# A change to a kernel

A Trainium2 kernel in raw Bass. Each change is traced through the code before it is run; then its result is given, and at the end why.

## The inputs

From the reference program:

~~~python
kernel_name = 'mk_conv_seq_d2_conv_nhwc192_r4_365d18'
~~~

The reference program's inputs, by name, type and shape:

~~~text
x: float32 [32, 56, 56, 48]
L0_conv_norm1_w: float32 [48]
L0_conv_norm1_b: float32 [48]
L0_conv_qkv_w: float32 [48, 144]
L0_conv_qkv_b: float32 [144]
L0_conv_proj_w: float32 [48, 48]
L0_conv_proj_b: float32 [48]
L0_conv_rpb_table: float32 [169, 6]
L0_conv_norm2_w: float32 [48]
L0_conv_norm2_b: float32 [48]
L0_conv_fc1_w: float32 [48, 192]
L0_conv_fc1_b: float32 [192]
L0_conv_fc2_w: float32 [192, 48]
L0_conv_fc2_b: float32 [48]
L1_conv_ln1_g: float32 [48]
L1_conv_ln1_b: float32 [48]
L1_conv_ln2_g: float32 [48]
L1_conv_ln2_b: float32 [48]
L1_conv_w_qkv_w: float32 [48, 144]
L1_conv_w_qkv_b: float32 [144]
L1_conv_w_proj_w: float32 [48, 48]
L1_conv_w_proj_b: float32 [48]
L1_conv_w_rel: float32 [169, 6]
L1_conv_s_qkv_w: float32 [48, 144]
L1_conv_s_qkv_b: float32 [144]
L1_conv_s_proj_w: float32 [48, 48]
L1_conv_s_proj_b: float32 [48]
L1_conv_s_rel: float32 [169, 6]
L1_conv_mlp_w1: float32 [48, 192]
L1_conv_mlp_b1: float32 [192]
L1_conv_mlp_w2: float32 [192, 48]
L1_conv_mlp_b2: float32 [48]
L1_conv_rel_index: int32 [49, 49]
~~~

## The kernel

This version passes the check below. Parts that the changes do not touch are left out, as marked.

~~~python
from contextlib import ExitStack
import numpy as np
import concourse.bass as bass
from concourse import mybir
B, H, W, C = 32, 56, 56, 48
HEADS, WIN, SHIFT = 6, 7, 3
D = C // HEADS
N = WIN * WIN
HID = 4 * C
REL = (2 * WIN - 1) ** 2
EPS = 1e-5
HI = 64
R = HI + C
M2 = HI + N
PAIRS = B // 2
G = H // WIN
STEPS = PAIRS * G
TOK = WIN * W
P = W // WIN
HN = HEADS * N
IMG = H * W
TP, TK = 98, 4
NPH = 3
UN = 8
XB = 8
HP = HEADS // 2
HC = HP * D
J = P // 2
HT = TOK // 2
RQ = 128
WN = HP * N
SW = WN + 1
MXC = 4 * 2 * HP
# ... lines 34 to 46 left out
    def before(self, n):
        return isinstance(self.u, int) and self.t == 0 and UN * self.u + self.c < n
    def mod(self, of):
        return self.c % of
def build(nc, A, out):
# ... lines 52 to 54 left out
    with ctx:
        def sb(name, shape, dt=fp32):
            return ctx.enter_context(nc.sbuf_tensor(name, shape, dt))
        def sem(name):
            return ctx.enter_context(nc.semaphore(name))
# ... lines 60 to 80 left out
        ident = sb("ident", [128, 128])
        center = sb("center", [R, 128])
        ones = sb("ones", [R, 128])
        headmask = sb("headmask", [RQ, HP])
        minus = sb("minus", [128, 1])
        eps = sb("eps", [R, 1])
        kcol = sb("kcol", [128, 2])
# ... lines 88 to 93 stand in the diff
        wp = sb("wp", [RQ, NPH, HI])
        w1 = sb("w1", [R, NPH, HID])
        w2ab = sb("w2ab", [128, NPH, HI])
        w2c = sb("w2c", [128, NPH, HI])
        GA1, BE1, GA2, BE2, BQ, BK, BV, BP, B2 = range(9)
        cols = sb("cols", [128, NPH, 9])
        b1c = sb("b1c", [128, NPH, 2])
        BASE = (0, 6, 7)
        bias = sb("bias", [128, 13, 2, 2, SW], fp32r)
        KT = sb("KT", [RQ, 4, J, 2, N])
# ... lines 104 to 111 stand in the diff
            tm = tmp("tm", [TP, 4, 2, TK * C])
            tz = tmp("tz", [TP, 4, TK, 128])
            cm = tmp("cm", [R, 4, TOK])
# ... lines 115 to 122 left out
            wvr = tmp("wvr", [R, NPH, C])
            wvh = tmp("wvh", [R, NPH, HI])
        xin = sb("xin", [R, XB, TOK])
        sq1 = sb("sq1", [R, 2, HT])
# ... lines 127 to 135 stand in the diff
        oT = sb("oT", [RQ, 2, J, N])
        x1 = sb("x1", [R, 2, WIN, W])
        sq2 = sb("sq2", [R, 2, HT])
        va2 = sb("va2", [R, 2, HT])
        rs2 = sb("rs2", [R, TOK])
        xn2 = sb("xn2", [R, TOK])
        hAB = sb("hAB", [128, 2, TOK])
        hC = sb("hC", [128, 2, HT])
        xout = sb("xout", [R, 2, TOK])
        pS = ctx.enter_context(nc.psum_tensor("pS", [128, 4, 512], fp32))
        pA = ctx.enter_context(nc.psum_tensor("pA", [128, 2, 512], fp32))
# ... lines 147 to 153 stand in the diff
        const_in = sem("const_in")
        par_in = sem("par_in")
        idx_in = sem("idx_in")
        onehot = sem("onehot")
        tab_mm = sem("tab_mm")
        set_up = sem("set_up")
        bias_mm = sem("bias_mm")
        scaled = sem("scaled")
        fold_mm = sem("fold_mm")
        fold = sem("fold")
        tm_in = [sem(f"tm_in{b}") for b in range(4)]
        tz_done, tr_done, cm_done = sem("tz_done"), sem("tr_done"), sem("cm_done")
        cm_out = [sem(f"cm_out{b}") for b in range(4)]
        cm_in = [sem(f"cm_in{b}") for b in range(4)]
        tr2_done, to_done = sem("tr2_done"), sem("to_done")
        to_out = [sem(f"to_out{b}") for b in range(4)]
        xin_in = [sem(f"xin_in{b}") for b in range(XB)]
        out_st = [sem(f"out_st{b}") for b in range(2)]
        ctr1_mm, sq1_done, var1_mm, va1_done, rs1_done, xn1_done = (
            sem(n) for n in ("ctr1_mm", "sq1_done", "var1_mm", "va1_done", "rs1_done", "xn1_done"))
# ... lines 174 to 184 stand in the diff
        fc1_mm, gelu_done = sem("fc1_mm"), sem("gelu_done")
        fc2_mm, x2_done = sem("fc2_mm"), sem("x2_done")
# ... lines 187 to 192 left out
        for t, ph in enumerate(PH):
# ... lines 194 to 206 left out
            for j, v in ((GA1, ph["g1"]), (BE1, ph["b1"]), (GA2, ph["g2"]), (BE2, ph["b2"]),
                         (BP, ph["bp"]), (B2, ph["c2"])):
                par += col(t, j, A[v])
            for k, j in enumerate((BQ, BK, BV)):
                par += headcol(t, j, bqkv, k * C)
            par.append((tab[:, t, 0, :], A[ph["table"]][0:128, :]))
# ... lines 213 to 219 stand in the diff
        def flat(tile):
            ap = tile[:]
            n = 1
            for d in ap.shape[1:]:
                n *= d
# ... lines 225 to 231 stand in the diff
                iteration(*(Step(0, (i + k) % STEPS, (i + k) // STEPS) if 0 <= i + k < NPH * STEPS else None
                            for k in ahead))
            for i in range(-1, begin):
                peeled(i)
            for t in range(NPH):
# ... lines 237 to 243 stand in the diff
            s = PH[j.t]["shift"]
            pair, g = j.val(1, 0) // G, j.val(1, 0) % G
# ... lines 246 to 259 left out
        def gv(j, scale=1, add=0):
            return j.val(scale, add + j.t * STEPS * scale)
        @block.sync
        def _(sp):
            for to, of in consts:
                sp.dma_start(to, of).then_inc(const_in, 16)
            def load_x(j):
                b = j.mod(4)
                if not j.before(4):
                    sp.wait_ge(tz_done, j.val(1, -3))
# ... lines 270 to 285 left out
            sp.wait_ge(onehot, 1)
            load_index(1)
            for b in range(4):
                sp.wait_ge(cm_out[b], 16 * STEPS // 4)
            sp.wait_ge(set_up, 1)
            def load(j):
                b = j.mod(XB)
                if not j.before(XB):
                    sp.wait_ge(x1_done, gv(j, 1, 1 - XB))
                if j.t:
                    done = (j.val(1, 0) // G) * G + (G + (j.t - 1) * STEPS)
                    for k in range(2):
                        sp.wait_ge(out_st[k], done * 16)
                for part in range(2):
                    sp.dma_start(xin[:, b, mine(part)], piece(j.t, j, part)).then_inc(xin_in[b], 16)
            def store(j):
                t = j.t
                b = j.mod(2)
# ... lines 304 to 336 stand in the diff
            def load_cm(j):
                b = j.mod(4)
                if not j.before(4):
                    sp.wait_ge(tr2_done, j.val(1, -3))
# ... lines 341 to 347 left out
        @block.gpsimd
        def _(pool):
# ... lines 350 to 356 stand in the diff
                pool.dma_start(scratch[0][bass.ds(j.val(1, 0) // G, 1), :, bass.ds((j.val(1, 0) % G) * TOK, TOK)]
                               .rearrange("a r n -> (a r) n"), cm[:, b]).then_inc(cm_out[b], 16)
            for c in range(UN):
# ... lines 360 to 363 left out
            def by_head(to, of, half):
                x = strided(of[:, 2 * half, 0, 0:1], [[2 * N, 2], [0, HP], [1, 2 * N]])
                m = strided(headmask[:, 0:1], [[0, 2], [1, HP], [0, 2 * N]])
# ... lines 367 to 401 stand in the diff
            def square(j, mm, src, dst, done):
                act.wait_ge(mm, gv(j, 1, 1))
                act.activation(dst[:, :, :], src[0:R, :, 0:HT], ACT.Square).then_inc(done, 1)
            def inverse_std(j, mm, src, va, rstd, va_done, done):
                act.wait_ge(mm, gv(j, 1, 1))
                act.activation(va[:, :, :], src[0:R, :, 0:HT], ACT.Ln, bias=eps[:, 0:1], scale=1.0 / C ** 3)\
                   .then_inc(va_done, 1)
                act.wait_ge(va_done, gv(j, 1, 1))
                act.activation(rstd[:, :], flat(va), ACT.Exp, scale=-0.5).then_inc(done, 1)
            def exps(j, k, b):
# ... lines 412 to 424 stand in the diff
                act.wait_ge(fc1_mm, gv(j, 2, part + 1))
# ... lines 426 to 454 stand in the diff
            def store_tm(j):
                b = j.mod(4)
# ... lines 457 to 464 left out
            for b in range(4):
                act.wait_ge(to_out[b], 16 * STEPS // 4)
        @block.vector
        def _(dve):
            chained = [0]
            def chain(ins):
                chained[0] += 1
                ins.then_inc(fold, 1)
                dve.wait_ge(fold, chained[0])
            def spread_x(j):
# ... lines 475 to 480 left out
                dve.tensor_copy(dst, src).then_inc(tz_done, 1)
            def evac_cm(j):
# ... lines 483 to 486 left out
                src = strided(bank[j.mod(2)][0:R, 0:1], [[1, TP], [TP, TK]])
                dve.tensor_copy(strided(cm[:, b, 0:1], [[TK, TP], [1, TK]]), src).then_inc(cm_done, 1)
            dve.wait_ge(zeroed, 1)
# ... lines 490 to 493 left out
            with dve.Fori(1, STEPS // UN) as u:
                for c in range(UN):
# ... lines 496 to 508 stand in the diff
            def heads(ap):
                return strided(ap, [[SW, 2], [N, HP], [1, N]])
            tables = 0
            for k, (_, ts_) in enumerate(TABLES):
# ... lines 513 to 517 left out
                dve.tensor_scalar(oh_hi[:, :], idx_f[:, :], kcol[:, 1:2], None, ALU.is_equal).then_inc(onehot, 1)
                for t in ts_:
# ... lines 520 to 522 left out
                    for way in range(2):
                        for r in (0, HI):
                            src = strided(bank[3 * way + t][r:r + N, 0:1], [[HP, 2], [1, HP], [HEADS, N]])
                            chain(dve.tensor_copy(heads(whole[r:r + N, way, 0, 0, 0:1]), src))
                            for kind in range(1, kinds):
                                for hh in range(2):
                                    last = dve.tensor_tensor(
# ... lines 530 to 536 left out
                    for n, pair in enumerate(pairs):
                        for edge in range(2 if kinds > 1 else 1):
                            at = BASE[t] + (2 * n + edge)
                            for way in range(2):
                                kind = pair[way] + edge
                                dve.tensor_copy(bias[0:HI, at, :, way, :], high[0:HI, way, kind, :, :])
# ... lines 543 to 548 stand in the diff
                m = bank[6]
                o = 8 * t
                chain(dve.tensor_tensor(cols[:, t, BQ:BV + 1], cols[:, t, BQ:BV + 1], m[:, o:o + 3], ALU.add))
# ... lines 552 to 560 left out
            for t in range(NPH):
# ... lines 562 to 569 left out
                last = dve.tensor_copy(w1[:, t], m[0:R, 2 * HI + C:2 * HI + C + HID])
                if t < NPH - 1:
                    chain(last)
            last.then_inc(set_up, 1)
            for b in range(4):
                dve.wait_ge(cm_out[b], 16 * STEPS // 4)
            def maxima(j, k, c):
                if c:
                    dve.wait_ge(s2_mm, gv(c, 4, k + 1))
# ... lines 579 to 614 stand in the diff
            def normal1(j):
                t, s = j.t, PH[j.t]["shift"]
                dve.wait_ge(rs1_done, gv(j, 1, 1))
                def windows(p0, n, j0, c0, w):
                    src = [[WIN, n], [W, WIN], [1, w]]
# ... lines 620 to 629 left out
            def residual1(j):
                t, s = j.t, PH[j.t]["shift"]
                dve.wait_ge(proj_mm, gv(j, 1, 1))
                if not j.before(2):
                    dve.wait_ge(x2_done, gv(j, 1, -1))
# ... lines 635 to 646 left out
            def normal2(j):
                dve.wait_ge(rs2_done, gv(j, 1, 1))
                dve.tensor_tensor(xn2[:, :], x1[:, j.mod(2)].rearrange("p r c -> p (r c)"), rs2[:, :], ALU.mult)\
                   .then_inc(xn2_done, 1)
            def residual2(j):
                t = j.t
                b = j.mod(2)
                dve.wait_ge(fc2_mm, gv(j, 1, 1))
                if not j.before(2):
                    dve.wait_ge(out_st[b], j.uses(2) * 32 + t * 32 * STEPS // 2)
                dve.scalar_tensor_tensor(xout[:, b].rearrange("p (i n) -> p i n", i=2), pB[0:R, :, 0:HT],
# ... lines 658 to 690 stand in the diff
                dve.wait_ge(tr2_done, j.val(1, 1))
                if not j.before(4):
                    dve.wait_ge(to_out[b], 16 * j.uses(4))
                src = strided(bank[j.mod(2)][0:TP, 0:1], [[R, TK], [HI, 2], [1, C]])
                dst = strided(tm[:, b, 0, 0:1], [[C, TK], [TK * C, 2], [1, C]])
                dve.tensor_copy(dst, src).then_inc(to_done, 1)
# ... lines 697 to 702 left out
        def _(pe):
            mm = pe.matmul
            pe.wait_ge(const_in, 16 * len(consts))
            def transpose_x(j):
# ... lines 707 to 712 left out
                last.then_inc(tr_done, 1)
# ... lines 714 to 720 left out
            for k, (_, ts_) in enumerate(TABLES):
                pe.wait_ge(onehot, k + 1)
                for t in ts_:
# ... lines 724 to 731 left out
                    last.then_inc(tab_mm, 1)
            for t in range(NPH):
                o = 8 * t
                be1, be2 = cols[0:C, t, BE1:BE1 + 1], cols[0:C, t, BE2:BE2 + 1]
                for r in (0, HI):
# ... lines 737 to 739 left out
                    last = mm(bank[6][r:r + HI, o + 4:o + 5], w1[0:C, t, 128:HID], be2, start=True, stop=True)
                last.then_inc(bias_mm, 1)
            pe.wait_ge(scaled, 1)
            for t in range(NPH):
# ... lines 744 to 750 left out
                mm(m[0:R, 2 * HI + C:2 * HI + C + HID], center[:, 0:R], w1[:, t], start=True, stop=True)\
                    .then_inc(fold_mm, 1)
            def ready():
# ... lines 754 to 766 stand in the diff
                    pe.wait_ge(mx_done, gv(b, 4, k))
                elif d:
                    pe.wait_ge(exp_done, gv(d, 4, 4))
                elif c:
                    pe.wait_ge(mx_done, gv(c, 4, 4))
                def last_row(j):
                    return (j.val(1, 0) % G + 1) // G
                for q in range(4):
                    edge = 1 if q >= 2 and k == J - 1 else 0
                    if b and c and b.t == c.t:
                        at = BASE[b.t]
                        if PH[b.t]["shift"]:
                            at = 2 * last_row(b) + 4 * last_row(c) + (edge + at)
                            rows = strided(bias[:, bass.ds(at, 1), q % 2, 0, 0:1], [[1, 2 * SW]])
                        else:
                            rows = strided(bias[:, at, q % 2, 0, 0:1], [[1, 2 * SW]])
                        mm(pS[:, q, S1:S1 + 2 * SW], stackr[:, :], rows, start=True, stop=False)
                    else:
                        for way, j in enumerate((b, c)):
                            if j:
                                at = BASE[j.t]
                                if PH[j.t]["shift"]:
                                    at += edge + (2 + 2 * way) * last_row(j)
                                mm(pS[:, q, way * SW:way * SW + SW], stackr[:, :], bias[:, at, q % 2, way, :],
                                   start=(way == 0 or not b), stop=False)
            def scores1(j, k, c):
# ... lines 793 to 799 stand in the diff
            def scores2(j, k):
# ... lines 801 to 810 stand in the diff
                for k in range(J):
                    for h in range(HP):
                        for i in range(2):
# ... lines 814 to 820 stand in the diff
                    r = HI * i
                    for half in range(2):
                        last = mm(to[HI * half:HI * half + HI, i, 0:HT], center[r:r + C, r:r + HI],
                                  x[r:r + C, HT * half:HT * half + HT], start=True, stop=True)
                return last
            def summed(to, x):
                for half in range(2):
                    r = HI * half
                    for i in range(2):
# ... lines 830 to 847 stand in the diff
                ready()
                x = flat(xn1)
                for w, o in ((wk, HT), (wq, 0)):
# ... lines 851 to 864 stand in the diff
                        last = mm(pA[HI * i:HI * i + N, 0, C * w:C * (w + 1)], x, wv[:, t, i], start=True, stop=True)
                last.then_inc(v_mm, 1)
# ... lines 867 to 874 stand in the diff
                    for i in range(2):
                        rolled = strided(oT[r:r + 32 + HC, i, 0, 0:1], [[WIN, WIN], [N, J], [1, WIN]])
                        last = mm(pB[HI * i:HI * i + HI, wh, 0:HT], wp[r:r + 32 + HC, t], rolled,
                                  start=True, stop=True)
                last.then_inc(proj_mm, 1)
            def center2(j):
                pe.wait_ge(x1_done, gv(j, 1, 1))
                ready()
                centered(pB, x1[:, j.mod(2)].rearrange("p r c -> p (r c)")).then_inc(ctr2_mm, 1)
# ... lines 884 to 890 stand in the diff
                ready()
                for i in range(2):
                    r = HI * i
                    for c in range(2):
                        last = mm(pB[HI * c:HI * c + HI, i, 0:TOK], w1[r:r + C, t, HI * c:HI * c + HI], xn2[r:r + C, :],
                                  start=True, stop=True)
# ... lines 897 to 908 stand in the diff
                t = j.t
                pe.wait_ge(gelu_done, gv(j, 2, 2))
                for half in range(2):
                    for i in range(2):
                        mm(pB[HI * i:HI * i + HI, half, 0:HT], w2ab[:, t], hAB[:, i, HT * half:HT * half + HT],
                           start=True, stop=False)
            def down_c(j):
                t = j.t
                for half in range(2):
                    r = HI * half
                    for i in range(2):
# ... lines 920 to 970 stand in the diff
                b = j.mod(4)
                pe.wait_ge(cm_in[b], 16 * j.uses(4) + 16)
                if not j.before(2):
                    pe.wait_ge(to_done, j.val(1, -1))
                for k in range(TK):
                    last = pe.transpose(bank[j.mod(2)][0:TP, k * R:(k + 1) * R],
                                        strided(cm[:, b, k:k + 1], [[TK, TP]]), ident[0:R, 0:R])
                last.then_inc(tr2_done, 1)
# ... lines 979 to 983 left out
def constants():
    eye = np.eye(128, dtype=np.float32)
    center = np.zeros((R, 128), np.float32)
# ... lines 987 to 999 stand in the diff
            stack[r:r + N, m:m + N] = np.eye(N)
    kcol = np.stack([np.arange(128), np.arange(128) + 128], 1).astype(np.float32)
    i, j = np.divmod(np.arange(N), WIN)
    col = (j[:, None] < WIN - SHIFT) != (j[None, :] < WIN - SHIFT)
# ... lines 1004 to 1010 stand in the diff
    from concourse.bass_utils import run_bass_kernel_spmd
# ... lines 1012 to 1021 left out
~~~

## The check

Each version is built for the chip and then run in the instruction-level simulator with its race detector on. The run must end, and the outputs must be finite and agree with the reference within bounds. A version can fail by a data race, a semaphore race, a deadlock, NaN or inf, wrong values, a read of memory that it has not written, or a refusal by the build. The simulator fills memory that was never written with NaN and refuses most reads of bytes that still belong to an earlier tile.

## Change 1, to the kernel above

~~~diff
--- before.py
+++ after.py
@@ -88,6 +88,8 @@
         regions = sb("regions", [M2, 3, N])
         stack = sb("stack", [128, 128])
         stackr = sb("stackr", [128, 128], fp32r)
+        select = sb("select", [M2, 2 * N])
+        spread = sb("spread", [128, 128])
         wq = sb("wq", [R, NPH, HI])
         wk = sb("wk", [R, NPH, HI])
         wv = sb("wv", [R, NPH, 2, C])
@@ -104,8 +106,7 @@
         Kbd = sb("Kbd", [RQ, 2, J, HP, 2, N])
         Qbd = sb("Qbd", [RQ, 2, J, HP, 2, N])
         V3 = sb("V3", [M2, 4, 2 * P, HP, 32])
-        mx = sb("mx", [M2, MXC + 128])
-        sums = sb("sums", [RQ, TOK])
+        mx = sb("mx", [M2, J, 128])
         with ExitStack() as early:
             def tmp(name, shape, dt=fp32):
                 return early.enter_context(nc.sbuf_tensor(name, shape, dt))
@@ -127,9 +128,8 @@
         va1 = sb("va1", [R, 2, HT])
         rs1 = sb("rs1", [R, TOK])
         xn1 = sb("xn1", [R, P, WIN, WIN])
-        Qt = sb("Qt", [RQ, 2, J, 2, N])
-        mxT = sb("mxT", [MXC, 2, M2])
-        E = sb("E", [M2, J, 4, HP, N])
+        Qt = sb("Qt", [RQ, 4, J, 2, N])
+        E = sb("E", [M2, 2, J, 4, HP, N])
         oS = sb("oS", [RQ, 2, HT])
         lo = sb("lo", [RQ, TOK])
         rb = sb("rb", [RQ, TOK])
@@ -147,7 +147,6 @@
         pB = ctx.enter_context(nc.psum_tensor("pB", [128, 2, 512], fp32))
         bank = [pS[:, k] for k in range(4)] + [pA[:, k] for k in range(2)] + [pB[:, k] for k in range(2)]
         S1, S2 = 0, SW
-        MT = TOK
         def strided(ap, dims):
             return bass.AP(ap.tensor, ap.offset, [list(ap.ap[0])] + [list(d) for d in dims])
         zeroed = sem("zeroed")
@@ -174,11 +173,10 @@
         q_mm, v_mm = sem("q_mm"), sem("v_mm")
         q_done, kT_done, v_done = sem("q_done"), sem("kT_done"), sem("v_done")
         kbd_done, qbd_done = sem("kbd_done"), sem("qbd_done")
-        s1_mm, mx_done, mxt_mm, mxT_done = sem("s1_mm"), sem("mx_done"), sem("mxt_mm"), sem("mxT_done")
-        mxd_in = [sem(f"mxd_in{k}") for k in range(2)]
+        s1_mm, mx_done, mxt_mm, qm_done = sem("s1_mm"), sem("mx_done"), sem("mxt_mm"), sem("qm_done")
         s2_mm, exp_done, pv_mm = sem("s2_mm"), sem("exp_done"), sem("pv_mm")
-        oS_done, sums_in, lo_done, rb_done, oT_done = (
-            sem(n) for n in ("oS_done", "sums_in", "lo_done", "rb_done", "oT_done"))
+        oS_done, sums_mm, lo_done, rb_done, oT_done = (
+            sem(n) for n in ("oS_done", "sums_mm", "lo_done", "rb_done", "oT_done"))
         proj_mm, x1_done, ctr2_mm, sq2_done, var2_mm, va2_done, rs2_done, xn2_done = (
             sem(n) for n in ("proj_mm", "x1_done", "ctr2_mm", "sq2_done", "var2_mm", "va2_done",
                              "rs2_done", "xn2_done"))
@@ -213,7 +211,7 @@
             par.append((tab[0:REL - 128, t, 1, :], A[ph["table"]][128:REL, :]))
         consts = [(ident[:, :], A["ident"]), (center[:, :], A["center"]), (ones[:, :], A["ones"]),
                   (headmask[:, :], A["headmask"]), (minus[:, :], A["minus"]), (kcol[:, :], A["kcol"]),
-                  (stack[:, :], A["stack"]),
+                  (stack[:, :], A["stack"]), (select[:, :], A["select"]), (spread[:, :], A["spread"]),
                   (regions[0:N, :, :], A["regions"]), (regions[HI:M2, :, :], A["regions"])]
         TABLES = [("rel_const", [0]), (L1 + "rel_index", [1, 2])]
         CLEARED = [tz, wq, wk, wv, wvr, wvh, wp, w1, w2ab, w2c, cols, b1c, tab, whole, neg, Qbd, V3, mx]
@@ -225,7 +223,7 @@
             return strided(ap, [[1, n]])
         block = ctx.enter_context(nc.Block())
         def sweep(eng, iteration):
-            ahead = (1, 0, -1, -2, -3)
+            ahead = (1, 0, -1, -2, -3, -4)
             begin = 5
             full = (STEPS - begin - 2) // UN
             def peeled(i):
@@ -237,7 +235,7 @@
                 with eng.Fori(0, full) as u:
                     for k in range(UN):
                         iteration(*(Step(u, begin + k + o, t) for o in ahead))
-                for i in range(begin + UN * full, STEPS + (begin if t < NPH - 1 else 3)):
+                for i in range(begin + UN * full, STEPS + (begin if t < NPH - 1 else 4)):
                     peeled(i + t * STEPS)
         SPLIT = WIN - SHIFT
         def piece(k, j, part):
@@ -304,33 +302,13 @@
                 sp.wait_ge(x2_done, gv(j, 1, 1))
                 for part in range(2):
                     sp.dma_start(piece(j.t + 1, j, part), xout[:, b, mine(part)]).then_inc(out_st[b], 16)
-            def spread_max(j, half):
-                sp.wait_ge(mxT_done, gv(j, 2, half + 1))
-                n = 2 * HP
-                for q in range(4):
-                    to = strided(Qbd[32 * q + HC:32 * q + HC + 1, j.mod(2), 2 * half, 0, 0, 0:1],
-                                 [[2 * N, n], [N, 2], [1, N]])
-                    of = strided(mxT[n * q:n * q + n, half, 0:1], [[HI, 2], [1, N]])
-                    sp.dma_start(to, of).then_inc(mxd_in[half], 16)
-            def spread_sums(j):
-                sp.wait_ge(oS_done, gv(j, 1, 1))
-                for q in range(4):
-                    of = flat(oS)[32 * q + HC:32 * q + HC + HP, :]
-                    of = bass.AP(of.tensor, of.offset, [list(of.ap[0]), [0, D], [1, TOK]])
-                    sp.dma_start(sums[32 * q:32 * q + HC, :], of).then_inc(sums_in, 16)
             load(Step(0, 0))
             load(Step(0, 1))
-            def iteration(a, b, c, d, e):
-                if d:
-                    spread_sums(d)
-                if c:
-                    spread_max(c, 1)
+            def iteration(a, b, c, d, e, f):
                 if a and not a.last() and not a.next().last():
                     load(a.next().next())
-                if b:
-                    spread_max(b, 0)
-                if e:
-                    store(e)
+                if f:
+                    store(f)
             sweep(sp, iteration)
             for b in range(2):
                 sp.wait_ge(out_st[b], 32 * NPH * STEPS // 2)
@@ -350,7 +328,6 @@
             for tile in CLEARED:
                 pool.memset(flat(tile), 0.0).then_inc(zeroed, 1)
             pool.memset(eps[:, :], EPS).then_inc(zeroed, 1)
-            pool.memset(sums[:, :], 1.0).then_inc(zeroed, 1)
             def store_cm(j):
                 b = j.mod(4)
                 pool.wait_ge(cm_done, j.val(1, 1))
@@ -367,35 +344,35 @@
                 y = strided(to[:, 2 * half, 0, 0, 0:1], [[2 * HP * N, 2], [2 * N, HP], [1, 2 * N]])
                 return pool.tensor_tensor(y, x, m, ALU.mult)
             def spread_k(j, half):
-                if half == 0:
-                    pool.wait_ge(kT_done, gv(j, 1, 1))
+                pool.wait_ge(kT_done, gv(j, 1, 1))
                 if not j.before(2):
                     pool.wait_ge(s1_mm, gv(j, 4, 2 * half - 6))
                 by_head(Kbd[:, j.mod(2)], KT[:, j.mod(4)], half).then_inc(kbd_done, 1)
             def spread_q(j, half):
-                if half == 0:
-                    pool.wait_ge(q_done, gv(j, 1, 1))
+                pool.wait_ge(qm_done, gv(j, 2, half + 1))
                 if not j.before(2):
                     pool.wait_ge(s2_mm, gv(j, 4, 2 * half - 6))
-                by_head(Qbd[:, j.mod(2)], Qt[:, j.mod(2)], half).then_inc(qbd_done, 1)
+                by_head(Qbd[:, j.mod(2)], Qt[:, j.mod(4)], half).then_inc(qbd_done, 1)
             def normalize(j):
                 pool.wait_ge(rb_done, gv(j, 1, 1))
                 if not j.before(1):
                     pool.wait_ge(proj_mm, gv(j, 1, 0))
                 pool.tensor_tensor(flat(oT), flat(oS), rb[:, :], ALU.mult).then_inc(oT_done, 1)
-            def iteration(a, b, c, d, e):
+            def iteration(a, b, c, d, e, f):
+                if e:
+                    normalize(e)
+                if c:
+                    spread_q(c, 0)
                 if b:
-                    spread_q(b, 0)
-                    spread_q(b, 1)
-                if d:
-                    normalize(d)
+                    spread_k(b, 1)
+                if c:
+                    spread_q(c, 1)
                 if a:
                     spread_k(a, 0)
-                    spread_k(a, 1)
             sweep(pool, iteration)
         @block.scalar
         def _(act):
-            act.wait_ge(zeroed, len(CLEARED) + 2)
+            act.wait_ge(zeroed, len(CLEARED) + 1)
             for to, of in par:
                 act.dma_start(to, of).then_inc(par_in, 16)
             act.preload_act_table_set("natural_log_exp_and_others")
@@ -412,13 +389,15 @@
                 act.wait_ge(s2_mm, gv(j, 4, k + 1))
                 if b:
                     act.wait_ge(mx_done, gv(b, 4, k + 1))
-                e = strided(E[:, k, 0, 0, 0:1], [[WN, 4], [1, WN]])
+                e = strided(E[:, j.mod(2), k, 0, 0, 0:1], [[WN, 4], [1, WN]])
                 s = strided(pS[0:M2, 0, S2:S2 + 1], [[512, 4], [1, WN]])
                 act.activation(e, s, ACT.Exp).then_inc(exp_done, 1)
             def inverse_sums(j):
-                act.wait_ge(sums_in, gv(j, 64, 64))
-                act.activation(lo[:, :], sums[:, :], ACT.Ln).then_inc(lo_done, 1)
+                act.wait_ge(sums_mm, gv(j, 1, 1))
+                act.activation(lo[:, :], pA[:, 1, 0:TOK], ACT.Ln).then_inc(lo_done, 1)
                 act.wait_ge(lo_done, gv(j, 1, 1))
+                if not j.before(1):
+                    act.wait_ge(oT_done, gv(j, 1, 0))
                 act.activation(rb[:, :], lo[:, :], ACT.Exp, scale=-1.0).then_inc(rb_done, 1)
             def hidden(j, part):
                 t, gelu = j.t, PH[j.t]["gelu"]
@@ -426,29 +405,29 @@
                 if part == 0:
                     to, of = hAB[:, :, :], pB[:, :, 0:TOK]
                 else:
-                    to, of = hC[:, :, :], pB[:, :, 0:HT]
+                    to, of = hC[:, :, :], pA[:, :, 0:HT]
                 act.activation(to, of, gelu, bias=b1c[:, t, part:part + 1]).then_inc(gelu_done, 1)
-            def iteration(a, b, c, d, e):
+            def iteration(a, b, c, d, e, f):
+                if e:
+                    square(e, ctr2_mm, pB, sq2, sq2_done)
                 if c:
                     exps(c, 0, b)
                 if a:
-                    square(a, ctr1_mm, pA, sq1, sq1_done)
+                    square(a, ctr1_mm, pB, sq1, sq1_done)
                 if e:
-                    square(e, ctr2_mm, pB, sq2, sq2_done)
+                    inverse_std(e, var2_mm, pA, va2, rs2, va2_done, rs2_done)
+                if a:
+                    inverse_std(a, var1_mm, pB, va1, rs1, va1_done, rs1_done)
                 if c:
                     exps(c, 1, b)
-                if a:
-                    inverse_std(a, var1_mm, pA, va1, rs1, va1_done, rs1_done)
-                if e:
-                    inverse_std(e, var2_mm, pB, va2, rs2, va2_done, rs2_done)
-                if d:
-                    inverse_sums(d)
-                if c:
-                    exps(c, 2, b)
                 if e:
                     hidden(e, 0)
                     hidden(e, 1)
                     act.preload_act_table_set("natural_log_exp_and_others")
+                if c:
+                    exps(c, 2, b)
+                if d:
+                    inverse_sums(d)
                 if c:
                     exps(c, 3, b)
             sweep(act, iteration)
@@ -496,13 +475,12 @@
                     spread_x(Step(u, c))
                     evac_cm(Step(u, c - 1))
             evac_cm(Step(0, STEPS - 1))
-            dve.wait_ge(zeroed, len(CLEARED) + 2)
+            dve.wait_ge(zeroed, len(CLEARED) + 1)
             dve.wait_ge(const_in, 16 * len(consts))
             dve.tensor_copy(stackr[:, :], stack[:, :])
             for h in range(HP):
                 lone = strided(V3[:, 0, 0, h, HC + h:HC + h + 1], [[HP * 32, 4 * 2 * P]])
                 dve.memset(lone, 1.0)
-            dve.memset(strided(V3[:, 0, 0, 0, HC + HP:HC + HP + 1], [[HP * 32, 4 * 2 * P], [1, 32 - HC - HP]]), 1.0)
             for t, ph in enumerate(PH):
                 for r in (0, HI):
                     chain(dve.tensor_scalar(neg[r:r + N, t], regions[r:r + N], ph["neg"], None, ALU.mult))
@@ -543,6 +521,7 @@
                                 last = dve.tensor_tensor(bias[HI:128, at, :, way, :], whole[HI:128, way, kind, :, :],
                                                          high[HI:128, way, kind, :, :], ALU.subtract)
                     chain(last)
+            chain(dve.memset(pA[:, 0, :], 0.0))
             dve.wait_ge(bias_mm, NPH)
             QS = float(D) ** -0.5
             for t in range(NPH):
@@ -579,36 +558,29 @@
                 else:
                     dve.wait_ge(s1_mm, gv(j, 4, k + 1))
                 s = strided(pS[0:M2, 0, S1:S1 + 1], [[512, 4], [N, HP], [1, N]])
-                m = strided(mx[:, MXC * (k // 2) + HP * (k % 2):MXC * (k // 2) + HP * (k % 2) + 1], [[2 * HP, 4], [1, HP]])
+                m = strided(mx[:, k, HC:HC + 1], [[32, 4], [1, HP]])
                 dve.tensor_reduce(m, s, AX.X, ALU.max).then_inc(mx_done, 1)
-            def evac_mx(j, half):
-                dve.wait_ge(qbd_done, gv(j, 2, half + 1))
+            def add_maxima(j, half):
                 dve.wait_ge(mxt_mm, gv(j, 2, half + 1))
-                if not j.before(1):
-                    dve.wait_ge(mxd_in[half], gv(j, 64, 0))
-                dve.tensor_copy(mxT[:, half, :], pA[0:MXC, 0, MT:MT + M2]).then_inc(mxT_done, 1)
+                q = strided(Qt[:, j.mod(4), 2 * half, 0, 0:1], [[1, 4 * N]])
+                dve.tensor_tensor(q, pA[:, 0, 0:4 * N], q, ALU.add).then_inc(qm_done, 1)
             def evac_k(j):
                 dve.wait_ge(q_mm, gv(j, 1, 1))
-                src = pA[0:RQ, :, HT:TOK].rearrange("p i (a n) -> p i a n", n=N)
+                src = pB[0:RQ, :, HT:TOK].rearrange("p i (a n) -> p i a n", n=N)
                 dst = strided(KT[:, j.mod(4), 0, 0, 0:1], [[N, 2], [2 * N, J], [1, N]])
                 dve.tensor_scalar(dst, src, cols[0:RQ, j.t, BK:BK + 1], None, ALU.add).then_inc(kT_done, 1)
             def evac_q(j):
                 dve.wait_ge(q_mm, gv(j, 1, 1))
-                if not j.before(2):
-                    dve.wait_ge(qbd_done, gv(j, 2, -2))
-                src = pA[0:RQ, :, 0:HT].rearrange("p i (a n) -> p i a n", n=N)
-                dst = strided(Qt[:, j.mod(2), 0, 0, 0:1], [[N, 2], [2 * N, J], [1, N]])
+                src = pB[0:RQ, :, 0:HT].rearrange("p i (a n) -> p i a n", n=N)
+                dst = strided(Qt[:, j.mod(4), 0, 0, 0:1], [[N, 2], [2 * N, J], [1, N]])
                 dve.tensor_scalar(dst, src, cols[0:RQ, j.t, BQ:BQ + 1], None, ALU.add).then_inc(q_done, 1)
             def evac_v(j):
                 dve.wait_ge(v_mm, gv(j, 1, 1))
                 src = strided(pA[0:M2, 0, 0:1], [[HC, 2 * P], [D, HP], [1, D]])
                 dst = strided(V3[:, j.mod(4), 0, 0, 0:1], [[HP * 32, 2 * P], [32 + D, HP], [1, D]])
                 dve.tensor_copy(dst, src).then_inc(v_done, 1)
-            def evac_o(j, c):
-                if c:
-                    dve.wait_ge(mxt_mm, gv(c, 2, 2))
-                else:
-                    dve.wait_ge(pv_mm, gv(j, 1, 1))
+            def evac_o(j):
+                dve.wait_ge(pv_mm, gv(j, 1, 1))
                 if not j.before(1):
                     dve.wait_ge(oT_done, gv(j, 1, 0))
                 dve.tensor_copy(oS[:, :, :], pA[0:RQ, :, 0:HT]).then_inc(oS_done, 1)
@@ -658,33 +630,34 @@
                                          cols[0:R, t, B2:B2 + 1],
                                          strided(x1[:, j.mod(2), 0, 0:1], [[HT, 2], [1, HT]]), ALU.add, ALU.add)\
                    .then_inc(x2_done, 1)
-            def iteration(a, b, c, d, e):
-                if d:
-                    evac_o(d, c)
-                if c:
-                    evac_mx(c, 1)
-                if b:
-                    maxima(b, 0, c)
+            def iteration(a, b, c, d, e, f):
+                if f:
+                    residual2(f)
                 if e:
                     residual1(e)
                 if b:
+                    evac_v(b)
+                    maxima(b, 0, c)
+                if c:
+                    add_maxima(c, 1)
+                if e:
+                    normal2(e)
+                if b:
                     maxima(b, 1, c)
+                if d:
+                    evac_o(d)
                 if a:
                     normal1(a)
-                if e:
-                    normal2(e)
                 if b:
                     maxima(b, 2, c)
                 if a:
                     evac_k(a)
+                if b:
+                    add_maxima(b, 0)
+                if a:
                     evac_q(a)
                 if b:
-                    evac_mx(b, 0)
                     maxima(b, 3, c)
-                if a:
-                    evac_v(a)
-                if e:
-                    residual2(e)
             sweep(dve, iteration)
             def gather_tm(j):
                 b = j.mod(4)
@@ -754,13 +727,20 @@
                 pe.nop(nofuse=True)
             def maxima_across(j, half):
                 pe.wait_ge(mx_done, gv(j, 4, 2 * half + 2))
-                mm(pA[:, 0, MT:MT + M2], mx[:, MXC * half:MXC * half + 128], ident[0:M2, 0:M2],
-                   start=True, stop=True).then_inc(mxt_mm, 1)
+                for k in range(2):
+                    last = mm(pA[:, 0, 2 * N * k:2 * N * (k + 1)], mx[:, 2 * half + k, :], select[:, :],
+                              start=True, stop=True)
+                last.then_inc(mxt_mm, 1)
+            def spread_sums(j):
+                pe.wait_ge(oS_done, gv(j, 1, 1))
+                mm(pA[:, 1, 0:TOK], spread[:, :], flat(oS), start=True, stop=True).then_inc(sums_mm, 1)
             def begin_scores(b, c, d, k):
                 if b:
+                    if k == 0:
+                        pe.wait_ge(q_done, gv(b, 1, 1))
                     pe.wait_ge(kbd_done, gv(b, 2, k // 2 + 1))
                 if c:
-                    pe.wait_ge(mxd_in[k // 2], gv(c, 64, 64))
+                    pe.wait_ge(qbd_done, gv(c, 2, k // 2 + 1))
                 if k and c:
                     pe.wait_ge(exp_done, gv(c, 4, k))
                 elif k:
@@ -793,7 +773,7 @@
                 for q in range(4):
                     for i in range(2):
                         last = mm(pS[HI * i:HI * i + N, q, S1:S1 + WN].rearrange("p (h n) -> p h n", n=N),
-                                  Qt[32 * q:32 * q + HC, j.mod(2), k, i, :],
+                                  Qt[32 * q:32 * q + HC, j.mod(4), k, i, :],
                                   strided(Kbd[32 * q:32 * q + HC, j.mod(2), k, 0, i, 0:1], [[2 * N, HP], [1, N]]),
                                   start=False, stop=not c)
                 last.then_inc(s1_mm, 1)
@@ -801,10 +781,16 @@
                 for q in range(4):
                     for i in range(2):
                         last = mm(pS[HI * i:HI * i + N, q, S2:S2 + WN].rearrange("p (h n) -> p h n", n=N),
-                                  KT[32 * q:32 * q + HC + 1, j.mod(4), k, i, :],
-                                  strided(Qbd[32 * q:32 * q + HC + 1, j.mod(2), k, 0, i, 0:1], [[2 * N, HP], [1, N]]),
+                                  KT[32 * q:32 * q + HC + HP, j.mod(4), k, i, :],
+                                  strided(Qbd[32 * q:32 * q + HC + HP, j.mod(2), k, 0, i, 0:1], [[2 * N, HP], [1, N]]),
                                   start=False, stop=True)
                 last.then_inc(s2_mm, 1)
+            def scores(b, c, d, k):
+                begin_scores(b, c, d, k)
+                if b:
+                    scores1(b, k, c)
+                if c:
+                    scores2(c, k)
             def values(j):
                 pe.wait_ge(exp_done, gv(j, 4, 4))
                 ready()
@@ -814,7 +800,7 @@
                             for q in range(4):
                                 last = mm(pA[32 * q:32 * q + 32, i, N * k:N * (k + 1)],
                                           V3[HI * i:HI * i + N, j.mod(4), 2 * (J * (q // 2) + k) + q % 2, h, :],
-                                          E[HI * i:HI * i + N, k, q, h, :], start=(h == 0), stop=(h == HP - 1))
+                                          E[HI * i:HI * i + N, j.mod(2), k, q, h, :], start=(h == 0), stop=(h == HP - 1))
                 last.then_inc(pv_mm, 1)
             def centered(to, x):
                 for i in range(2):
@@ -830,18 +816,14 @@
                         last = mm(to[HI * i:HI * i + HI, half, 0:HT], ones[r:r + C, r:r + HI],
                                   x[r:r + C, i, :], start=True, stop=True)
                 return last
-            def center1(j, c, d):
+            def center1(j):
                 pe.wait_ge(xin_in[j.mod(XB)], j.uses(XB) * 32 + 32 + j.t * 32 * STEPS // XB)
-                if c:
-                    pe.wait_ge(mxT_done, gv(c, 2, 2))
-                elif not j.before(1):
-                    pe.wait_ge(v_done, gv(j, 1, 0))
                 ready()
-                centered(pA, xin[:, j.mod(XB)]).then_inc(ctr1_mm, 1)
+                centered(pB, xin[:, j.mod(XB)]).then_inc(ctr1_mm, 1)
             def var1(j):
                 pe.wait_ge(sq1_done, gv(j, 1, 1))
                 ready()
-                summed(pA, sq1).then_inc(var1_mm, 1)
+                summed(pB, sq1).then_inc(var1_mm, 1)
             def query_key(j):
                 t = j.t
                 pe.wait_ge(xn1_done, gv(j, 1, 1))
@@ -851,14 +833,11 @@
                     for i in range(2):
                         r = HI * i
                         for wh in range(2):
-                            last = mm(pA[HI * wh:HI * wh + HI, i, o:o + HT], w[r:r + C, t],
+                            last = mm(pB[HI * wh:HI * wh + HI, i, o:o + HT], w[r:r + C, t],
                                       x[r:r + C, HT * wh:HT * wh + HT], start=True, stop=True)
                 last.then_inc(q_mm, 1)
-            def value(j, b):
+            def value(j):
                 t = j.t
-                pe.wait_ge(q_done, gv(j, 1, 1))
-                if b:
-                    pe.wait_ge(mxT_done, gv(b, 2, 1))
                 for w in range(P):
                     x = strided(xn1[:, w, 0, 0:1], [[1, N]])
                     for i in range(2):
@@ -867,8 +846,6 @@
             def project(j):
                 t = j.t
                 pe.wait_ge(oT_done, gv(j, 1, 1))
-                if not j.before(1):
-                    pe.wait_ge(x2_done, gv(j, 1, 0))
                 ready()
                 for wh in range(2):
                     r = HI * wh
@@ -884,7 +861,7 @@
             def var2(j):
                 pe.wait_ge(sq2_done, gv(j, 1, 1))
                 ready()
-                summed(pB, sq2).then_inc(var2_mm, 1)
+                summed(pA, sq2).then_inc(var2_mm, 1)
             def up(j):
                 t = j.t
                 pe.wait_ge(xn2_done, gv(j, 1, 1))
@@ -897,12 +874,11 @@
                 last.then_inc(fc1_mm, 1)
             def up_c(j):
                 t = j.t
-                pe.wait_ge(gelu_done, gv(j, 2, 1))
                 ready()
                 for i in range(2):
                     r = HI * i
                     for half in range(2):
-                        last = mm(pB[HI * half:HI * half + HI, i, 0:HT], w1[r:r + C, t, 128:HID],
+                        last = mm(pA[HI * half:HI * half + HI, i, 0:HT], w1[r:r + C, t, 128:HID],
                                   xn2[r:r + C, HT * half:HT * half + HT], start=True, stop=True)
                 last.then_inc(fc1_mm, 1)
             def down_ab(j):
@@ -920,51 +896,82 @@
                         last = mm(pB[HI * i:HI * i + HI, half, 0:HT], w2c[r:r + HI, t], hC[r:r + HI, i, :],
                                   start=False, stop=True)
                 last.then_inc(fc2_mm, 1)
-            def iteration(a, b, c, d, e):
-                if (c or d) and b:
-                    pe.wait_ge(v_done, gv(b, 1, 1))
+            def iteration(a, b, c, d, e, f):
+                if b:
+                    if c:
+                        pe.wait_ge(qm_done, gv(c, 2, 1))
+                    value(b)
+                if e:
+                    if f:
+                        pe.wait_ge(x2_done, gv(f, 1, 1))
+                    elif b:
+                        pe.wait_ge(q_done, gv(b, 1, 1))
+                    project(e)
+                if b or c:
+                    scores(b, c, d, 0)
+                if e:
+                    center2(e)
+                if c:
+                    if b:
+                        pe.wait_ge(v_done, gv(b, 1, 1))
+                    else:
+                        pe.wait_ge(qm_done, gv(c, 2, 1))
+                    maxima_across(c, 1)
+                if a:
+                    if e:
+                        pe.wait_ge(sq2_done, gv(e, 1, 1))
+                    elif b:
+                        pe.wait_ge(q_done, gv(b, 1, 1))
+                    center1(a)
+                if e:
+                    if c:
+                        pe.wait_ge(qm_done, gv(c, 2, 2))
+                    pe.wait_ge(lo_done, gv(e, 1, 1))
+                    var2(e)
+                if b or c:
+                    scores(b, c, d, 1)
+                if a:
+                    var1(a)
                 if d:
+                    if e:
+                        pe.wait_ge(va2_done, gv(e, 1, 1))
+                    elif c:
+                        pe.wait_ge(qm_done, gv(c, 2, 2))
                     values(d)
-                if c:
-                    maxima_across(c, 1)
-                for k in range(J):
-                    if k == 2 and b:
-                        if a:
-                            pe.wait_ge(va1_done, gv(a, 1, 1))
-                        elif c:
-                            pe.wait_ge(mxT_done, gv(c, 2, 2))
-                        maxima_across(b, 0)
-                    if b or c:
-                        begin_scores(b, c, d, k)
-                    if b:
-                        scores1(b, k, c)
-                    if c:
-                        scores2(c, k)
-                    if k == 0:
-                        if e:
-                            project(e)
-                        if a:
-                            center1(a, c, d)
-                        if e:
-                            center2(e)
-                    if k == 1:
-                        if a:
-                            var1(a)
-                        if e:
-                            var2(e)
-                    if k == 2:
-                        if e:
-                            up(e)
-                        if a:
-                            query_key(a)
-                        if e:
-                            up_c(e)
-                    if k == 3:
-                        if a:
-                            value(a, b)
-                        if e:
-                            down_ab(e)
-                            down_c(e)
+                if e:
+                    if a:
+                        pe.wait_ge(va1_done, gv(a, 1, 1))
+                    up(e)
+                    if d:
+                        pe.wait_ge(oS_done, gv(d, 1, 1))
+                    up_c(e)
+                if b or c:
+                    scores(b, c, d, 2)
+                if a:
+                    if e:
+                        pe.wait_ge(gelu_done, gv(e, 2, 1))
+                    query_key(a)
+                if b:
+                    if e:
+                        pe.wait_ge(gelu_done, gv(e, 2, 2))
+                    elif d:
+                        pe.wait_ge(oS_done, gv(d, 1, 1))
+                    elif c:
+                        pe.wait_ge(qm_done, gv(c, 2, 2))
+                    else:
+                        pe.wait_ge(v_done, gv(b, 1, 1))
+                    maxima_across(b, 0)
+                if d:
+                    if e:
+                        pe.wait_ge(gelu_done, gv(e, 2, 2))
+                    spread_sums(d)
+                if b or c:
+                    scores(b, c, d, 3)
+                if e:
+                    if a:
+                        pe.wait_ge(q_done, gv(a, 1, 1))
+                    down_ab(e)
+                    down_c(e)
             sweep(pe, iteration)
             pe.wait_ge(x2_done, NPH * STEPS)
             def transpose_out(j):
@@ -987,13 +994,21 @@
     ones = np.zeros((R, 128), np.float32)
     headmask = np.zeros((RQ, HP), np.float32)
     minus = np.zeros((128, 1), np.float32)
+    spread = np.zeros((128, 128), np.float32)
+    select = np.zeros((M2, 2 * N), np.float32)
     for r in (0, HI):
         ones[r:r + C, r:r + C] = 1.0
         center[r:r + C, r:r + C] = C * np.eye(C) - 1.0
     for q in range(4):
-        minus[32 * q + HC, 0] = -1.0
+        spread[32 * q + HC, 32 * q + HC + HP:32 * q + 32] = 1.0
         for h in range(HP):
+            minus[32 * q + HC + h, 0] = -1.0
             headmask[32 * q + D * h:32 * q + D * (h + 1), h] = 1.0
+            headmask[32 * q + HC + h, h] = 1.0
+            spread[32 * q + HC + h, 32 * q + D * h:32 * q + D * (h + 1)] = 1.0
+            spread[32 * q + HC + h, 32 * q + HC + h] = 1.0
+    for r, m in ((0, 0), (HI, N)):
+        select[r:r + N, m:m + N] = np.eye(N)
     stack = np.zeros((128, 128), np.float32)
     for r in (0, HI):
         for m in (0, HI):
@@ -1004,7 +1019,7 @@
     row = (i[:, None] < WIN - SHIFT) != (i[None, :] < WIN - SHIFT)
     regions = np.stack([col, row, col | row], 1).astype(np.float32)
     rel = ((i[:, None] - i[None, :] + WIN - 1) * (2 * WIN - 1) + j[:, None] - j[None, :] + WIN - 1)
-    return dict(ident=eye, center=center, ones=ones, headmask=headmask, minus=minus, stack=stack, kcol=kcol,
+    return dict(ident=eye, center=center, ones=ones, headmask=headmask, minus=minus, stack=stack, select=select, spread=spread, kcol=kcol,
                 regions=regions, rel_const=rel.reshape(-1).astype(np.int32))
 def kernel(**inputs):
     import concourse.bacc as bacc
~~~

### Trace

1. Hunks in order.
   - New constants `select` [113,98] and `spread` [128,128].
   - `mx` becomes [M2,J,128]; `sums` and `mxT` go.
   - `Qt` gets 4 slots and `E` 2.
   - Semaphores: `mxd_in`, `mxT_done` and `sums_in` go; `qm_done` and `sums_mm` come.
   - `sweep` gains a sixth stage f = i-4.
   - SP loses both spreading DMAs.
   - Pool is reordered, and `spread_q` waits `qm_done`.
   - ACT and DVE are reordered; pA/pB are swapped for center1, var1, q/k, var2 and up_c.
   - DVE gains `add_maxima` and a pA memset.
   - PE gets a new order with explicit bank waits.
   - `headmask` and `minus` grow.

2. Space. Fixed tensors come to about 94 KB: bias 30784, V3 24576, Kbd and Qbd 9408 each, KT 6272, the rest small. The late ones are about 67 KB, with E 18816, xin 12544 and Qt 6272. The early tensors, about 81 KB, lie on the bytes that the late ones reuse, so the peak is about 175 KB; against roughly 208 KiB that leaves ample room.

3. Algebra of the maxima. `mx[:, k, HC:HC+1]` with [[32,4],[1,3]] places head h of q at column 32q+24+h; other columns are zero, since `mx` is in `CLEARED`. `mm(pA[:,0,98k..], mx[:,2*half+k,:], select)` gives row 32q+24+h, column 49i+n. The slice `Qt[:, slot, 2*half, ...]` of 4N = 196 has the same (k,i,n) order. Rows 0..23 receive zero. Does `scores1` suffer? It reads rows 0..23 only, and `add_maxima(j,half)` follows mx_done of those k's anyway. `Qbd` row 24+h is masked by `headmask[32q+HC+h, h]`; KT rows 24..26 should be -1 through `minus`, whose application to `cols` is left out. `scores2` contracts 27 rows, so it subtracts head h's maximum.

4. Sums. `lone` puts a one at V3 column 24+h, so oS row 24+h holds head h's sum. `spread` copies it to rows 8h..8h+7 and to itself; rows 27..31 take row 24's sum, so Ln never sees 0. All 128 rows of `pA[:,1,0:392]` are written. The removed ones in V3 columns 27..31 are not needed.

5. First reads. `evac_v` reads pA rows 0:113, while `value` writes rows 0..48 and 64..112 only. Are rows 49..63 unwritten at step 0, now that center1 uses pB? `chain(dve.memset(pA[:, 0, :], 0.0))` writes the bank. At that point the tables in banks 0..5 have been copied by the same engine, the printed bias matmuls are in bank 6, and the fold waits `scaled`, signalled later. That closes it. `select` and `spread` travel in `consts`, and PE waits `16 * len(consts)`. Pool now makes len(CLEARED)+1 increments; both printed full waits agree.

6. Sweep counts. STEPS = 128, full = 121//8 = 15, so the loop covers i = 5..124. Peeled i = 125..132 joins the next phase; in the last phase i ends at 131 local, where f = 127. In the loop the smallest index is 5-4 = 1. No step is lost.

7. pA on PE, middle trip.
   - `value(b)` on bank 0: its last writer was maxima_across(c,0), closed by `qm_done(c,2,1)`.
   - maxima_across(c,1) waits `v_done(b)`.
   - `var2(e)` on both banks waits `qm_done(c,2,2)` and `lo_done(e)`; the latter frees bank 1 from the previous trip's sums.
   - `values(d)` waits `va2_done(e)`; `up_c` waits `oS_done(d)`.
   - maxima_across(b,0) and spread_sums(d) wait `gelu_done(e,2,2)`.
   DVE then reads bank 0 while ACT reads bank 1: different banks.

8. pB, middle trip. `project(e)` waits `x2_done(f)`; center2 waits `x1_done(e)`; center1(a) waits `sq2_done(e)`; var1 waits sq1_done; up waits `va1_done(a)`; query_key waits gelu 1; down_ab waits `q_done(a)`. For q_done to cover evac_k too, DVE order must hold: evac_k is earlier on DVE, which the Trainium skill describes as strict FIFO with the next op waiting on the pipe to empty.

9. Edge trips.
   - i=0 (a=1, b=0): maxima_across(b,0) takes the `else` branch, v_done(0); center1 waits q_done(0).
   - i=1: it takes `elif c`, qm_done(c,2,2); scores k=0 waits mx_done(c,4).
   - i=2: values(0) waits qm_done(c,2); maxima_across waits oS_done.
   - i=3: f is absent, so project waits q_done(b).
   - Tail with c only as newest: maxima_across waits qm_done(c,2,1).
   - Tail with e only: up_c has no oS wait, but xn2_done in `up` implies rs2, hence the Ln read of pA.

10. Buffers whose waits were removed.
   - `evac_q` no longer waits `qbd_done`: slot a%4 was last read by spread_q(a-4), two trips back. PE waited qbd_done for it before later scores, and q_mm(a) comes after.
   - E[c%2] was last read by values(c-2), the previous trip. `exps(c,0)` waits s2_mm of this trip; matmuls complete in order on PE, so the reads are finished.
   - `mx[:,0:2]` is rewritten after add_maxima(c,0) of the last trip; `mx[:,2:4]` only after add_maxima(c,1), earlier on DVE than maxima(b,2).
   - xn1 is overwritten by normal1(a); evac_v(b), earlier on DVE, waited v_mm(b).
   - rb is rewritten after the new wait `oT_done, gv(j,1,0)`.
   - lo: sums_mm(d) follows project(d-1), which waited oT_done(d-1), after rb.
   - add_maxima reads Qt written by evac_q on the same engine; mxt_mm follows PE's q_done wait, a semaphore order.
   - KT and V3 keep four slots; their a-4 and b-4 readers precede q_mm and v_mm on PE.

11. Pool counts. spread_k half 0 of step s runs at trip s-1 and half 1 at trip s, so kbd_done climbs 2s+1, 2s+2 in order. For half 0, s1_mm >= 4j-6 means k = 0,1 of step j-2 are done; half 1 needs 4j-4. spread_q uses s2_mm the same way. Reading KT for half 1 one trip later is safe with 4 slots.

12. Deadlock walk of one trip. DVE residual2, residual1; PE scores0; ACT square(e), exps 0 after maxima 0. PE maxima_across(c,1) → add_maxima(c,1) → var2 → ACT rs2 → normal2. PE scores1 needs exp 1 only. var1 → ACT va1, rs1; DVE maxima 1 → exps 1; values → evac_o, whose oT_done(e) comes first on Pool. up → up_c → both gelus. scores2 needs exp 2 and Pool's spread_q(c,1) and spread_k(b,1), both enabled. query_key after normal1; maxima_across(b,0); sums → lo, rb after exps 2; scores3 needs exp 3; evac_q → down. No wait points forward.

13. Legality. add_maxima has one PSUM input. The spread matmul has 392 columns in one bank. up_c and var2 put row tile i in pA bank i, as required for row tiles.

14. Weighing. No fault was met. The riskiest new access is pA bank 1 shared by the sums, var2, values and up_c; `pe.wait_ge(lo_done, gv(e, 1, 1))` closes it between the sums and var2, and the other waits of step 7 close the rest. The remaining risk is in omitted lines, such as those applying `minus`. The forecast is that the version passes.

Verdict before the run: it passes the check (chance of passing: 84 in 100).

### Result

The version passed the check. It also gave the right result on a Trainium2 chip.

## Why change 1 passed

A near version read memory that it had not written, or went out of bounds:

~~~text
RuntimeError: Attempt to read data for psum tensor pA (id: 2) accessed memory that's partially uninitialized
~~~

From that version to this one:

~~~diff
--- before.py
+++ after.py
@@ -522,4 +522,5 @@
                                                          high[HI:128, way, kind, :, :], ALU.subtract)
                     chain(last)
+            chain(dve.memset(pA[:, 0, :], 0.0))
             dve.wait_ge(bias_mm, NPH)
             QS = float(D) ** -0.5
@@ -736,4 +737,6 @@
             def begin_scores(b, c, d, k):
                 if b:
+                    if k == 0:
+                        pe.wait_ge(q_done, gv(b, 1, 1))
                     pe.wait_ge(kbd_done, gv(b, 2, k // 2 + 1))
                 if c:
~~~

The easiest place to break was the first `evac_v`. It reads `pA[0:M2, 0, ...]`, partitions 0 to 112 and 384 columns, while `value` writes only `pA[HI * i:HI * i + N, 0, ...]`, partitions 0 to 48 and 64 to 112.

Before the change, `center1` and `query_key` wrote `pA` over all 128 partitions, columns 0 to 391, so partitions 49 to 63 were covered. Both now write `pB`. The line `chain(dve.memset(pA[:, 0, :], 0.0))` covers the gap.

The near version lacks that line, and its message says a read of `pA` was "partially uninitialized". The message names no instruction; `evac_v` of step 0 is the likely reader. The rule comes from the check: a version can fail by a read of memory that it has not written. The stale partitions would land in V3 rows 49 to 63, which `V3[HI * i:HI * i + N, ...]` in `values` skips.

The other added line, `pe.wait_ge(q_done, gv(b, 1, 1))`, orders `scores1` after `evac_q`. `kbd_done` reaches back only to `kT_done`, so at step 0 it does not cover Qt. The message says nothing of this; that race is not run.

The trace in hindsight. Step 5 decided it: it asked whether "rows 49..63" of `pA` bank 0 stay unwritten at step 0, and closed that with the memset, the line the near version lacks.

The `q_done` wait in `begin_scores` got no step of its own; step 10 only leans on "PE's q_done wait". The final weighing named the sharing of `pA` bank 1 as riskiest, while the near run broke on bank 0's coverage.

Step 3 rested on left-out lines that apply `minus`, and step 5 partly on the unseen signal of `scaled`. The build accepted the space that step 2 estimated.

To carry over. When a change moves matmul outputs from one PSUM tensor to another, check whether every partition and column that a wide evacuation of the old tensor reads is still written before its first read.
